# A change to a kernel

A Trainium2 kernel in Tile. Each change is traced through the code before it is run; then its result is given, and at the end why.

## The inputs

From the reference program:

~~~python
kernel_name = 'mk_seq_postln_d1_jaxref_r4_7253f3'
~~~

The reference program's inputs, by name, type and shape:

~~~text
L0_attn_x: float32 [8, 1024, 256]
L0_attn_Wq: float32 [256, 256]
L0_attn_bq: float32 [256]
L0_attn_Wk: float32 [256, 256]
L0_attn_bk: float32 [256]
L0_attn_Wv: float32 [256, 256]
L0_attn_bv: float32 [256]
L0_attn_Wo: float32 [256, 256]
L0_attn_bo: float32 [256]
L0_attn_ln_g: float32 [256]
L0_attn_ln_b: float32 [256]
L0_ffn_ln1_g: float32 [256]
L0_ffn_ln1_b: float32 [256]
L0_ffn_w1: float32 [1024, 256]
L0_ffn_b1: float32 [1024]
L0_ffn_ln2_g: float32 [1024]
L0_ffn_ln2_b: float32 [1024]
L0_ffn_w2: float32 [256, 1024]
L0_ffn_b2: float32 [256]
~~~

## The kernel

This version passes the check below.

~~~python
from contextlib import ExitStack
import concourse.bass as bass
import concourse.tile as tile
from concourse import mybir
from concourse.masks import make_identity
from concourse._compat import with_exitstack
F32 = mybir.dt.float32
I32 = mybir.dt.int32
F32R = mybir.dt.float32r
AF = mybir.ActivationFunctionType
ALU = mybir.AluOpType
AX = mybir.AxisListType
P = 128
EPS = 1e-5
XBUFS = 9
BANKS = {"tp": 1, "w": 3, "ph": 2, "pf": 2}
LAG = 6
RING = 10
ROUND = 12582912.0
@with_exitstack
def attn_ffn_postln_kernel(
    ctx: ExitStack,
    tc: tile.TileContext,
    x: bass.AP,
    wqkv: bass.AP,
    wo: bass.AP,
    w1: bass.AP,
    w2: bass.AP,
    rows: bass.AP,
    cols: bass.AP,
    out: bass.AP,
):
    nc = tc.nc
    B, N, C = x.shape
    HID = w1.shape[1]
    D = 16
    H = C // D
    KC = C // P
    HC = HID // P
    NT = N // P
    G = 4
    NB = NT // G
    TB = G * P
    const = ctx.enter_context(tc.tile_pool(name="const", bufs=1))
    xpool = ctx.enter_context(tc.tile_pool(name="xpool", bufs=XBUFS))
    small = ctx.enter_context(tc.tile_pool(name="small", bufs=4))
    big = ctx.enter_context(tc.tile_pool(name="big", bufs=1))
    ps = ctx.enter_context(tc.tile_pool(name="ps", bufs=2, space=bass.MemoryType.PSUM))
    wqkv_sb = const.tile([P, KC, 3 * C], F32, name="wqkv_sb")
    wo_sb = const.tile([P, KC, C], F32, name="wo_sb")
    t1 = const.tile([P, KC, HID], F32R, name="t1")
    t2 = const.tile([P, HC, C + 2], F32R, name="t2")
    rows_sb = const.tile([P, 3, C], F32, name="rows_sb")
    cols_sb = const.tile([P, cols.shape[1]], F32, name="cols_sb")
    blocks = [(b, g) for b in range(B) for g in range(NB)]
    xs = {}
    def of_block(dram, i):
        b, g = blocks[i]
        return dram[b].rearrange("(p t) c -> p t c", p=P)[:, g * G : (g + 1) * G, :]
    def load(i):
        if i < len(blocks):
            xs[i] = xpool.tile([P, G, C], F32, tag="x", name=f"x_{i}")
            nc.sync.dma_start(xs[i], of_block(x, i))
    w3 = wqkv.rearrange("(k p) o -> p k o", p=P)
    bkv = const.tile([P, 2 * KC], F32, name="bkv")
    b1 = const.tile([P, HC], F32, name="b1")
    load(0)
    nc.scalar.dma_start(wqkv_sb[:, :, C : 2 * C], w3[:, :, C : 2 * C])
    with nc.allow_non_contiguous_dma("vectors of 512 and 1024"):
        nc.gpsimd.dma_start(bkv, rows[C : 3 * C].rearrange("(i p) -> p i", p=P))
    nc.sync.dma_start(wqkv_sb[:, :, 0:C], w3[:, :, 0:C])
    nc.gpsimd.dma_start(rows_sb[:, 0, :], rows[0:C].partition_broadcast(P))
    load(1)
    nc.sync.dma_start(cols_sb, cols)
    nc.sync.dma_start(wo_sb, wo.rearrange("(k p) o -> p k o", p=P))
    nc.sync.dma_start(wqkv_sb[:, :, 2 * C :], w3[:, :, 2 * C :])
    load(2)
    nc.sync.dma_start(
        rows_sb[:, 1:3, :].rearrange("p a c -> p (a c)"),
        rows[3 * C : 5 * C].partition_broadcast(P),
    )
    with nc.allow_non_contiguous_dma("vectors of 512 and 1024"):
        nc.sync.dma_start(b1, rows[5 * C :].rearrange("(i p) -> p i", p=P))
    bq_b, bo_b, b2_b = rows_sb[:, 0, :], rows_sb[:, 1, :], rows_sb[:, 2, :]
    ln_g, ln_b = cols_sb[:, 0:2], cols_sb[:, 2:4]
    ln1_g, ln1_b = cols_sb[:, 4:6], cols_sb[:, 6:8]
    ln2_g, ln2_b = cols_sb[:, 8:16], cols_sb[:, 16:24]
    ident = const.tile([P, P], F32, name="ident")
    make_identity(nc, ident)
    ones = const.tile([P, P], F32, name="ones")
    nc.vector.memset(ones, 1.0)
    mhalf = const.tile([P, 2 * G], F32, name="mhalf")
    nc.vector.memset(mhalf, -0.5)
    pick = const.tile([2, 2, P], F32, name="pick")
    for i in range(2):
        nc.vector.tensor_scalar(pick[:, i, :], ones[:2, :], ident[:2, i : i + 1], None, ALU.mult)
    mask = const.tile([P, P], F32, name="mask")
    nc.gpsimd.memset(mask, 1.0)
    mask3 = mask.rearrange("p (h d) -> p h d", d=D)
    nc.gpsimd.affine_select(
        out=mask3, in_=mask3, compare_op=ALU.is_ge, fill=0.0, base=0,
        pattern=[[-D, P // D], [0, D]], channel_multiplier=1,
    )
    nc.gpsimd.affine_select(
        out=mask3, in_=mask3, compare_op=ALU.is_ge, fill=0.0, base=D - 1,
        pattern=[[D, P // D], [0, D]], channel_multiplier=-1,
    )
    def finish_all(steps):
        while True:
            try:
                next(steps)
            except StopIteration as end:
                return end.value
    def power(v, name):
        n = v.shape[1]
        y = small.tile([P, 2 * G], F32, tag="ny", name=f"ny_{name}")[:, :n]
        t = small.tile([P, 2 * G], F32, tag="nt", name=f"nt_{name}")[:, :n]
        nc.gpsimd.tensor_tensor(y, v, mhalf[:, :n], ALU.pow)
        yield LAG
        nc.vector.tensor_tensor(t, y, y, ALU.mult)
        yield
        nc.vector.scalar_tensor_tensor(t, t, -0.5, v, ALU.mult, ALU.mult)
        yield
        nc.vector.scalar_tensor_tensor(y, t, 1.5, y, ALU.add, ALU.mult)
        return y
    gs1 = const.tile([P, KC], F32, name="gs1")
    inv2 = const.tile([P, 1], F32, name="inv2")
    bh = const.tile([P, HC], F32, name="bh")
    shift = const.tile([P, 1], F32, name="shift")
    gm = const.tile([P, HC], F32, name="gm")
    g2sum = const.tile([P, C], F32, name="g2sum")
    bout = const.tile([P, C], F32, name="bout")
    w1s, w2s = (
        [big.tile([P, 2 * TB], F32, tag="u", bufs=RING, name=f"{name}_{i}") for i in range(2)]
        for name in ("w1", "w2")
    )
    for k in range(KC):
        nc.sync.dma_start(w1s[k], w1[k * P : (k + 1) * P, :])
    load(3)
    for k in range(2):
        nc.sync.dma_start(
            w2s[k].rearrange("p (j c) -> p j c", c=C),
            w2.rearrange("(j p) c -> p j c", p=P)[:, 4 * k : 4 * k + 4, :],
        )
    for i in range(4, XBUFS):
        load(i)
    def quantise(parts, t_sb, inv, name):
        part = small.tile([P, 2], F32, tag="part", name=f"part_{name}")
        for i, w in enumerate(parts):
            yield
            size = big.tile([P, 2 * TB], F32, tag="u", bufs=RING, name=f"size_{name}_{i}")
            nc.scalar.activation(size, w, AF.Abs, accum_out=part[:, i : i + 1])
        yield
        one = small.tile([P, 1], F32, tag="one", name=f"one_{name}")
        nc.vector.tensor_reduce(one, part, AX.X, ALU.add)
        yield
        total = ps.tile([P, TB], F32, tag="tp", bufs=1, name=f"total_{name}")
        nc.tensor.matmul(total[:, 0:1], ones, one, start=True, stop=True)
        mean = small.tile([P, 1], F32, tag="mean", name=f"mean_{name}")
        nc.vector.tensor_scalar(mean, total[:, 0:1], 1.0 / (C * HID), 1e-5, ALU.mult, ALU.max)
        scale = small.tile([P, 1], F32, tag="scale", name=f"scale_{name}")
        nc.vector.reciprocal(scale, mean)
        nc.vector.reciprocal(inv, scale)
        for i, w in enumerate(parts):
            yield
            nc.scalar.activation(w, w, AF.Copy, scale=scale)
            yield
            for c in range(0, 2 * TB, TB):
                piece = w[:, c : c + TB]
                nc.vector.tensor_scalar(piece, piece, 1.0, ROUND, ALU.min, ALU.add)
                nc.vector.tensor_scalar(t_sb(i, c), piece, -ROUND, -1.0, ALU.add, ALU.max)
                yield
    def rows_of(w, vecs, n, name):
        m = vecs(0).shape[1]
        pr = ps.tile([P, TB], F32, tag="tp", bufs=1, name=f"pr_{name}")
        for j in range(n):
            nc.tensor.matmul(pr[:m, :C], vecs(j), w(j), start=(j == 0), stop=(j == n - 1))
        row = big.tile([P, TB], F32, tag="u", bufs=RING, name=f"row_{name}")[:m, :C]
        nc.vector.tensor_copy(row, pr[:m, :C])
        yield
        pb = ps.tile([P, 2, C], F32, tag="tp", bufs=1, name=f"pb_{name}")
        for i in range(m):
            nc.tensor.matmul(
                pb[:, i, :], pick[:m, i, :], row, start=(i == 0), stop=(i == m - 1),
                skip_group_check=True,
            )
        return pb
    def prepare1():
        inv1 = const.tile([P, 1], F32, name="inv1")
        yield from quantise(w1s, lambda k, c: t1[:, k, c : c + TB], inv1, "w1")
        nc.vector.tensor_scalar(gs1, ln1_g, inv1, None, ALU.mult)
        yield
        pb = ps.tile([P, TB], F32, tag="tp", bufs=1, name="pb1")
        for j in range(HC):
            for k in range(KC):
                nc.tensor.matmul(
                    pb[:, j : j + 1], t1[:, k, j * P : (j + 1) * P].bitcast(F32),
                    ln1_b[:, k : k + 1], start=(j == 0 and k == 0),
                    stop=(j == HC - 1 and k == KC - 1), skip_group_check=True,
                )
        nc.vector.scalar_tensor_tensor(bh, pb[:, 0:HC], inv1, b1, ALU.mult, ALU.add)
    def prepare2():
        yield from quantise(w2s, lambda i, c: t2[:, 4 * i + c // C : 4 * i + c // C + 2, :C], inv2, "w2")
        yield
        gb = cols_sb[:, 8:24].rearrange("p (v j) -> p v j", v=2)
        pg = yield from rows_of(
            lambda j: t2[:, j, :C].bitcast(F32), lambda j: gb[:, :, j], HC, "2"
        )
        nc.vector.tensor_copy(g2sum, pg[:, 0, :])
        nc.vector.scalar_tensor_tensor(bout, pg[:, 1, :], inv2, b2_b, ALU.mult, ALU.add)
        yield
        power = const.tile([P, HC], F32, name="power")
        nc.vector.tensor_scalar(
            power.bitcast(I32), ln2_g.bitcast(I32), -0x800000, None, ALU.bitwise_and
        )
        nc.vector.tensor_scalar(
            gm.bitcast(I32), ln2_g.bitcast(I32), 0x7FFFFF, 0x3F800000,
            ALU.bitwise_and, ALU.bitwise_or,
        )
        inv = const.tile([P, HC], F32, name="inv_gm")
        nc.vector.reciprocal(inv, gm)
        nc.vector.tensor_copy(t2[:, :, C], inv)
        nc.vector.tensor_tensor(t2[:, :, C + 1], inv, t2[:, :, C].bitcast(F32), ALU.subtract)
        for j in range(HC):
            if j % 2 == 0:
                yield
            nc.vector.tensor_scalar(
                t2[:, j, :C], t2[:, j, :C].bitcast(F32), power[:, j : j + 1], None, ALU.mult
            )
    rs2_all = const.tile([P, B * NT], F32, name="rs2_all")
    wo_c = const.tile([P, KC, C], F32, name="wo_c")
    crow = const.tile([P, C], F32, name="crow")
    def prepare0():
        yield
        pc = yield from rows_of(
            lambda k: wo_sb[:, k, :], lambda k: ln_b[:, k : k + 1], KC, "0"
        )
        nc.vector.tensor_tensor(crow, pc[:, 0, :], bo_b, ALU.add)
        yield
        pm = ps.tile([P, TB], F32, tag="tp", bufs=1, name="ps_mean")
        for k in range(KC):
            nc.vector.tensor_scalar(
                wo_c[:, k, :], wo_sb[:, k, :], ln_g[:, k : k + 1], None, ALU.mult
            )
            nc.tensor.matmul(
                pm[:, 0:C], ones, wo_c[:, k, :], start=(k == 0), stop=(k == KC - 1)
            )
        for k in range(KC):
            nc.vector.scalar_tensor_tensor(
                wo_c[:, k, :], pm[:, 0:C], -1.0 / C, wo_c[:, k, :], ALU.mult, ALU.add
            )
    order = ctx.enter_context(tc.manual_schedule())
    xT, q, qT, ekT, ek, pa = {}, {}, {}, {}, {}, {}
    es, mb, z, mx, a0, aT, sT, sm = {}, {}, {}, {}, {}, {}, {}, {}
    ys, mvo = {}, {}
    def x_of(i):
        return xs[i]
    at = ["tp"]
    def bank(name):
        return ps.tile([P, TB], F32, tag=at[0], bufs=BANKS[at[0]], name=name)
    def turned(dst, src, k, name):
        pt = bank(name)
        for t in range(G):
            nc.tensor.transpose(pt[:, t * P : (t + 1) * P], src[:, t, k * P : (k + 1) * P], ident)
        nc.scalar.copy(dst, pt)
    def turn_x(i, k):
        if i >= len(blocks):
            return
        if k == 0:
            xT[i] = big.tile([P, KC, TB], F32, tag="xT", bufs=2, name=f"xT_{i}")
        turned(xT[i][:, k, :], x_of(i), k, f"ptx_{i}_{k}")
    def keys(i, c):
        b, g = blocks[i]
        if g == 0 and c == 0:
            mb[b] = small.tile([P, NB, KC], F32, tag="mb", name=f"mb_{b}")
            z[b] = small.tile([P, NB, KC], F32, tag="z", name=f"z_{b}")
        if c == 0:
            mx[i] = small.tile([P, KC], F32, tag="mx", name=f"mx_{i}")
            ekT[i] = []
        pk = ps.tile([P, TB], F32, tag="w", bufs=3, name=f"pk_{i}_{c}")
        for k in range(KC):
            nc.tensor.matmul(
                pk, wqkv_sb[:, k, C + c * P : C + (c + 1) * P], xT[i][:, k, :],
                start=(k == 0), stop=(k == KC - 1),
            )
        nc.vector.tensor_reduce(mx[i][:, c : c + 1], pk, AX.X, ALU.max)
        ekT[i].append(pk)
    def keys_bias(i):
        b, g = blocks[i]
        nb = small.tile([P, KC], F32, tag="nb", name=f"nb_{i}")
        nc.vector.tensor_tensor(mb[b][:, g, :], mx[i], bkv[:, 0:KC], ALU.add)
        more(1)
        nc.vector.tensor_tensor(nb, bkv[:, 0:KC], mb[b][:, g, :], ALU.subtract)
        mx[i] = nb
    def keys_exp(i):
        b, g = blocks[i]
        dst = big.tile([P, KC, TB], F32, tag="ekT", name=f"ekT_{i}")
        for c in range(KC):
            nc.scalar.activation(
                dst[:, c, :], ekT[i][c], AF.Exp, bias=mx[i][:, c : c + 1],
                accum_out=z[b][:, g, c : c + 1],
            )
        ekT[i] = dst
    def turn_keys(i, t):
        if t == 0:
            ek[i] = big.tile([P, G, C], F32, tag="ek", name=f"ek_{i}")
        pt = bank(f"pte_{i}_{t}")
        for n in range(2):
            for c in range(KC):
                nc.tensor.transpose(
                    pt[:, (n * KC + c) * P : (n * KC + c + 1) * P],
                    ekT[i][:, c, (t + n) * P : (t + n + 1) * P], ident,
                )
        nc.scalar.copy(ek[i][:, t : t + 2, :].rearrange("p t c -> p (t c)"), pt)
    def queries(i, t):
        if t == 0:
            q[i] = big.tile([P, G, C], F32, tag="q", bufs=2, name=f"q_{i}")
        pq = ps.tile([P, 2, C], F32, tag="w", bufs=3, name=f"pq_{i}_{t}")
        for n in range(2):
            for k in range(KC):
                nc.tensor.matmul(
                    pq[:, n, :], xT[i][:, k, (t + n) * P : (t + n + 1) * P],
                    wqkv_sb[:, k, 0:C], start=(k == 0), stop=(k == KC - 1),
                )
        nc.vector.tensor_tensor(
            q[i][:, t : t + 2, :], pq, bq_b.unsqueeze(1).to_broadcast([P, 2, C]), ALU.add
        )
    def heads(i):
        return q[i].rearrange("p t (h d) -> p (t h) d", d=D)
    def queries_max(i):
        qm = small.tile([P, G * H], F32, tag="qm", bufs=2, name=f"qm_{i}")
        nc.vector.tensor_reduce(qm, heads(i), AX.X, ALU.max)
        nc.gpsimd.tensor_tensor(
            heads(i), heads(i), qm.unsqueeze(2).to_broadcast([P, G * H, D]), ALU.subtract
        )
    def queries_exp(i):
        nc.scalar.activation(heads(i), heads(i), AF.Exp)
    def queries_sum(i):
        rq = small.tile([P, G * H], F32, tag="rq", bufs=2, name=f"rq_{i}")
        nc.vector.tensor_reduce(rq, heads(i), AX.X, ALU.add)
        more(1)
        nc.vector.reciprocal(rq, rq)
        nc.gpsimd.tensor_tensor(
            heads(i), heads(i), rq.unsqueeze(2).to_broadcast([P, G * H, D]), ALU.mult
        )
    def turn_queries(i, k):
        if not 0 <= i < len(blocks):
            return
        if k == 0:
            qT[i] = big.tile([P, KC, TB], F32, tag="qT", bufs=2, name=f"qT_{i}")
        turned(qT[i][:, k, :], q[i], k, f"ptq_{i}_{k}")
    def keys_x(i, c):
        if c == 0:
            pa[i] = ps.tile([P, KC, C], F32, tag="w", bufs=3, name=f"pa_{i}")
        for t in range(G):
            nc.tensor.matmul(
                pa[i][:, c, :], ek[i][:, t, c * P : (c + 1) * P], x_of(i)[:, t, :],
                start=(t == 0), stop=(t == G - 1),
            )
    def blocks_sum(b):
        m = small.tile([P, KC], F32, tag="m", name=f"m_{b}")
        nc.vector.tensor_tensor(m, mb[b][:, 0, :], mb[b][:, 1, :], ALU.max)
        e = small.tile([P, NB, KC], F32, tag="e", name=f"e_{b}")
        more(1)
        nc.vector.tensor_tensor(
            e, mb[b], m.unsqueeze(1).to_broadcast([P, NB, KC]), ALU.subtract
        )
        nc.scalar.activation(e, e, AF.Exp)
        es[b] = e, m
    def blocks_weights(b):
        e, m = es[b]
        nc.vector.tensor_tensor(z[b], z[b], e, ALU.mult)
        more(1)
        nc.vector.tensor_tensor(m, z[b][:, 0, :], z[b][:, 1, :], ALU.add)
        more(1)
        nc.vector.reciprocal(m, m)
        more(1)
        nc.vector.tensor_tensor(e, e, m.unsqueeze(1).to_broadcast([P, NB, KC]), ALU.mult)
    def first_block(b):
        e, _ = es[b]
        for c in range(KC):
            nc.scalar.activation(
                a0[b][:, c, :], a0[b][:, c, :], AF.Copy, scale=e[:, 0, c : c + 1]
            )
    def second_block(b):
        e, _ = es[b]
        for c in range(KC):
            nc.vector.scalar_tensor_tensor(
                a0[b][:, c, :], pa[2 * b + 1][:, c, :], e[:, 1, c : c + 1], a0[b][:, c, :],
                ALU.mult, ALU.add,
            )
    def state_turn(b):
        pt = bank(f"pta_{b}")
        for k in range(KC):
            for c in range(KC):
                nc.tensor.transpose(
                    pt[:, (k * KC + c) * P : (k * KC + c + 1) * P],
                    a0[b][:, c, k * P : (k + 1) * P], ident,
                )
        aT[b] = big.tile([P, KC, C], F32, tag="aT", name=f"aT_{b}")
        nc.scalar.copy(aT[b].rearrange("p k c -> p (k c)"), pt)
    def state_values(b):
        pst = bank(f"pst_{b}")
        sT[b] = big.tile([P, KC, P], F32, tag="sT", name=f"sT_{b}")
        for c in range(KC):
            for k in range(KC):
                nc.tensor.matmul(
                    pst[:, c * P : (c + 1) * P],
                    wqkv_sb[:, k, 2 * C + c * P : 2 * C + (c + 1) * P],
                    aT[b][:, k, c * P : (c + 1) * P], start=(k == 0), stop=(k == KC - 1),
                )
        for c in range(KC):
            nc.vector.scalar_tensor_tensor(
                sT[b][:, c, :], pst[:, c * P : (c + 1) * P], bkv[:, KC + c : KC + c + 1],
                mask, ALU.add, ALU.mult,
            )
    def state_out(b, c):
        if c == 0:
            sm[b] = big.tile([P, KC, P + C], F32, tag="sm", name=f"sm_{b}")
        pm = bank(f"psm_{b}_{c}")
        s0, m0 = (0, P) if c == 0 else (C, 0)
        nc.tensor.transpose(pm[:, s0 : s0 + P], sT[b][:, c, :], ident)
        nc.tensor.matmul(
            pm[:, m0 : m0 + C], sT[b][:, c, :], wo_c[:, c, :], start=True, stop=True
        )
        nc.scalar.copy(sm[b][:, c, :], pm[:, 0 : P + C])
    def attend(i, t):
        if not 0 <= i < len(blocks):
            return
        b, g = blocks[i]
        if t == 0:
            mvo[i] = small.tile([P, G, 2], F32, tag="mvo", name=f"mvo_{i}")
            ys[i] = big.tile([P, G, C], F32, tag="y", bufs=3, name=f"y_{i}")
        po = bank(f"po_{i}_{t}")
        for c in range(KC):
            nc.tensor.matmul(
                po[:, c * P : c * P + P + C], qT[i][:, c, t * P : (t + 1) * P],
                sm[b][:, c, :], start=(c == 0), stop=(c == KC - 1), skip_group_check=True,
            )
        o = big.tile([P, KC, P], F32, tag="o", bufs=4, name=f"o_{i}_{t}")
        nc.scalar.copy(o, po.rearrange("p (i c) -> p i c", c=P)[:, 0:4:3, :])
        nc.scalar.copy(ys[i][:, t, :], po[:, P : P + C])
        st = small.tile([P, 6], F32, tag="sto", name=f"sto_{i}_{t}")
        def rest():
            nc.vector.bn_stats(st, o.rearrange("p i c -> p (i c)"))
            yield
            nc.vector.bn_aggr(mvo[i][:, t, :], st)
        soon.append([rest(), 0])
    def norm(i):
        v = small.tile([P, 2 * NT], F32, tag="nv", name=f"nvo_{i}")[:, :G]
        nc.vector.tensor_scalar(v, mvo[i][:, :, 1], EPS, None, ALU.add)
        rs = yield from power(v, f"o_{i}")
        yield
        mv = small.tile([P, G, 2], F32, tag="mvy", name=f"mvy_{i}")
        for t in range(G):
            x_t = x_of(i)[:, t, :]
            nc.vector.scalar_tensor_tensor(
                x_t, ys[i][:, t, :], rs[:, t : t + 1], x_t, ALU.mult, ALU.add
            )
            yield
            st = small.tile([P, 6], F32, tag="st", name=f"st_y_{i}_{t}")
            nc.vector.bn_stats(st, x_t)
            yield
            nc.vector.bn_aggr(mv[:, t, :], st)
            yield
        v = small.tile([P, 2 * NT], F32, tag="nv", name=f"nvy_{i}")[:, : 2 * G]
        nc.vector.tensor_scalar(v[:, :G], mv[:, :, 1], EPS, None, ALU.add)
        yield
        nc.vector.tensor_scalar(v[:, G:], mv[:, :, 1], 1.0 + EPS, EPS * EPS, ALU.mult, ALU.add)
        rs = yield from power(v, f"y_{i}")
        yield
        sh = small.tile([P, G], F32, tag="shy", name=f"shy_{i}")
        nc.vector.scalar_tensor_tensor(sh, mv[:, :, 0], -1.0, rs[:, :G], ALU.mult, ALU.mult)
        rs2 = rs2_all[:, i * G : (i + 1) * G]
        yield
        nc.vector.tensor_tensor(rs2, rs[:, G:], rs[:, :G], ALU.mult)
        yield
        nc.vector.tensor_tensor(rs2, rs2, v[:, :G], ALU.mult)
        for t in range(G):
            applies.append((x_of(i)[:, t, :], sh[:, t : t + 1], rs[:, t : t + 1]))
    h0, hT, ph, u, sq, sqs, sums, sn, pf, mv, rs, sc, ms, zs = ({} for _ in range(14))
    def enter(i):
        h0[i] = big.tile([P, G, C], F32, tag="h0", name=f"h0_{i}")
        rs2 = rs2_all[:, i * G : (i + 1) * G]
        nc.gpsimd.tensor_tensor(
            h0[i], x_of(i), rs2.unsqueeze(2).to_broadcast([P, G, C]), ALU.mult
        )
        nc.gpsimd.dma_start(
            x_of(i), bout.unsqueeze(1).to_broadcast([P, G, C]), accum_op=ALU.add
        )
    def turn_input(i, k):
        if k == 0:
            tag = "xT" if i == len(blocks) - 2 else "hT"
            hT[i] = [
                big.tile([P, KC, TB], F32R, tag=tag, bufs=2, name=f"hT_{i}_{n}") for n in range(2)
            ]
        pt = bank(f"pth_{i}_{k}")
        for t in range(G):
            nc.tensor.transpose(
                pt[:, t * P : (t + 1) * P], h0[i][:, t, k * P : (k + 1) * P], ident
            )
        gain, (hi, lo) = gs1[:, k : k + 1], hT[i]
        nc.scalar.activation(hi[:, k, :], pt, AF.Copy, scale=gain)
        nc.vector.scalar_tensor_tensor(
            lo[:, k, :], pt, gain, hi[:, k, :].bitcast(F32), ALU.mult, ALU.subtract
        )
    held = small.tile([P, HC], F32, tag="held", bufs=1, name="held")
    def make_shift():
        one = small.tile([P, 1], F32, tag="one", name="one_shift")
        nc.scalar.activation(held, bh, AF.Gelu, accum_out=one)
        pk = ps.tile([P, TB], F32, tag="tp", bufs=1, name="pshift")
        nc.tensor.matmul(pk[:, 0:1], ones, one, start=True, stop=True)
        nc.vector.tensor_scalar(shift, pk[:, 0:1], -1.0 / HID, None, ALU.mult)
    def hidden(n):
        i, j = n // HC, n % HC
        ph[n] = ps.tile([P, TB], F32, tag="ph", bufs=2, name=f"ph_{n}")
        for s in range(2):
            for k in range(KC):
                nc.tensor.matmul(
                    ph[n], t1[:, k, j * P : (j + 1) * P], hT[i][s][:, k, :],
                    start=(s == 0 and k == 0), stop=(s == 1 and k == KC - 1),
                )
        nc.scalar.activation(ph[n], ph[n], AF.Gelu, bias=bh[:, j : j + 1])
        u[n] = big.tile([P, 2, TB], F32R, tag="u", bufs=RING, name=f"u_{n}")
        nc.scalar.activation(u[n][:, 0, :], ph[n], AF.Copy, scale=gm[:, j : j + 1])
        if n == 0:
            make_shift()
        if j == 0:
            sums[i] = big.tile([P, 2, TB], F32, tag="sums", bufs=2, name=f"sums_{i}")
        if j % 2 == 0:
            sq[i] = sums[i] if j == 0 else big.tile(
                [P, 2, TB], F32, tag="sq", bufs=2, name=f"sq_{n}"
            )
        sqs[n] = sq[i][:, j % 2, :]
        nc.scalar.activation(sqs[n], ph[n], AF.Square, bias=shift)
    def lower(n):
        i, j = n // HC, n % HC
        nc.vector.scalar_tensor_tensor(
            u[n][:, 1, :], ph[n], gm[:, j : j + 1], u[n][:, 0, :].bitcast(F32),
            ALU.mult, ALU.subtract,
        )
        if i < len(blocks) - 2:
            if j % 2 == 1 and j > 1:
                nc.gpsimd.dma_start(sums[i], sq[i], accum_op=ALU.add)
        elif j > 0:
            add_squares(n - 1)
            if j == HC - 1:
                add_squares(n)
    def add_squares(n):
        i, j = n // HC, n % HC
        if j > 0:
            nc.vector.tensor_tensor(sums[i][:, 0, :], sums[i][:, 0, :], sqs[n], ALU.add)
    def sum_halves(i):
        if i >= len(blocks) - 2:
            return
        nc.gpsimd.dma_start(sums[i][:, 0, :], sums[i][:, 1, :], accum_op=ALU.add)
    def sum_squares(i):
        pq = bank(f"psq_{i}").rearrange("p (t c) -> p t c", t=G)
        for t in range(G):
            nc.tensor.transpose(pq[:, t, :], sums[i][:, 0, t * P : (t + 1) * P], ident)
        sn[i] = small.tile([P, G], F32, tag="sn", name=f"sn_{i}")
        nc.vector.tensor_reduce(sn[i], pq, AX.X, ALU.add)
    def product(n, m):
        i, j = n // HC, n % HC
        if j == 0:
            tag = "w" if m == 1 and i > len(blocks) - 4 else "pf"
            pf[i, m] = [
                ps.tile([P, TB], F32, tag=tag, bufs=BANKS[tag], name=f"pf_{i}_{2 * m + t}")[:, : C + 2]
                for t in range(2)
            ]
        for t in range(2):
            for s in range(2):
                nc.tensor.matmul(
                    pf[i, m][t], u[n][:, s, (2 * m + t) * P : (2 * m + t + 1) * P], t2[:, j, :],
                    start=(j == 0 and s == 0), stop=(j == HC - 1 and s == 1),
                )
        if j == HC - 1:
            if m == 0:
                while behind:
                    more(1)
                zs[i] = big.tile([P, G, C + 2], F32, tag="z", name=f"z_{i}")
            for t in range(2):
                nc.scalar.copy(zs[i][:, 2 * m + t, :], pf[i, m][t])
            if i == len(blocks) - 1:
                (later if m else behind).append([rest(i, (2 * m, 2 * m + 2)), 0])
    def scales(i, tiles):
        lo, hi = tiles
        n = G if lo == 0 and i > 0 else 0
        v = small.tile([P, 2 * G], F32, tag="nv", name=f"nv_f_{i}_{lo}")[:, : n + hi - lo]
        if n:
            nc.vector.tensor_scalar(v[:, :n], mv[i - 1][:, :, 1], EPS, None, ALU.add)
            yield
        total = small.tile([P, G], F32, tag="total", name=f"total_{i}_{lo}")[:, : hi - lo]
        nc.vector.tensor_reduce(total, zs[i][:, lo:hi, C : C + 2], AX.X, ALU.add)
        yield
        dev = small.tile([P, G], F32, tag="dev", name=f"dev_{i}_{lo}")[:, : hi - lo]
        nc.vector.tensor_scalar(dev, total, 1.0 / HID, shift, ALU.mult, ALU.add)
        yield
        nc.vector.scalar_tensor_tensor(dev, dev, -1.0, dev, ALU.mult, ALU.mult)
        yield
        nc.vector.scalar_tensor_tensor(
            v[:, n:], sn[i][:, lo:hi], 1.0 / HID, dev, ALU.mult, ALU.add
        )
        yield
        nc.vector.tensor_scalar(v[:, n:], v[:, n:], EPS, EPS, ALU.add, ALU.max)
        r = yield from power(v, f"f_{i}_{lo}")
        if n:
            rs[i - 1] = r[:, :n]
        yield
        if lo == 0:
            sc[i] = small.tile([P, G], F32, tag="sc", name=f"sc_{i}")
            ms[i] = small.tile([P, G], F32, tag="ms", name=f"ms_{i}")
        nc.vector.tensor_scalar(sc[i][:, lo:hi], r[:, n:], inv2, None, ALU.mult)
        yield
        nc.vector.scalar_tensor_tensor(
            ms[i][:, lo:hi], total, -1.0 / HID, sc[i][:, lo:hi], ALU.mult, ALU.mult
        )
    def rest(i, tiles):
        lo, hi = tiles
        yield from scales(i, tiles)
        if lo == 0:
            if i > 0:
                finish(i - 1, rs[i - 1])
            mv[i] = small.tile([P, G, 2], F32, tag="mvf", name=f"mvf_{i}")
        for t in range(lo, hi):
            x_t = x_of(i)[:, t, :]
            yield
            nc.vector.scalar_tensor_tensor(
                x_t, zs[i][:, t, :C], sc[i][:, t : t + 1], x_t, ALU.mult, ALU.add
            )
            yield
            nc.vector.scalar_tensor_tensor(x_t, g2sum, ms[i][:, t : t + 1], x_t, ALU.mult, ALU.add)
        for t in range(lo, hi):
            st = small.tile([P, 6], F32, tag="st", name=f"st_f_{i}_{t}")
            yield
            nc.vector.bn_stats(st, x_of(i)[:, t, :])
            yield
            nc.vector.bn_aggr(mv[i][:, t, :], st)
        if i == len(blocks) - 1:
            yield
            v = small.tile([P, 2 * G], F32, tag="nv", name=f"nv_last_{lo}")[:, : hi - lo]
            nc.vector.tensor_scalar(v, mv[i][:, lo:hi, 1], EPS, None, ALU.add)
            r = yield from power(v, f"last_{lo}")
            sh = small.tile([P, G], F32, tag="sh", name=f"sh_{i}_{lo}")[:, : hi - lo]
            nc.vector.scalar_tensor_tensor(sh, mv[i][:, lo:hi, 0], -1.0, r, ALU.mult, ALU.mult)
            for t in range(lo, hi):
                x_t = x_of(i)[:, t, :]
                nc.scalar.activation(
                    x_t, x_t, AF.Identity, bias=sh[:, t - lo : t - lo + 1],
                    scale=r[:, t - lo : t - lo + 1],
                )
            nc.sync.dma_start(of_block(out, i)[:, lo:hi, :], x_of(i)[:, lo:hi, :])
    def finish(i, rs):
        sh = small.tile([P, G], F32, tag="sh", name=f"sh_{i}")
        nc.vector.scalar_tensor_tensor(sh, mv[i][:, :, 0], -1.0, rs, ALU.mult, ALU.mult)
        for t in range(G):
            x_t = x_of(i)[:, t, :]
            nc.gpsimd.tensor_scalar(
                x_t, x_t, rs[:, t : t + 1], sh[:, t : t + 1], ALU.mult, ALU.add
            )
        nc.sync.dma_start(of_block(out, i), x_of(i))
        load(i + XBUFS)
    def preparations():
        yield from prepare0()
        yield from prepare1()
        yield from prepare2()
    prep, applies = preparations(), []
    soon, behind, later = [], [], []
    low = []
    def more(n):
        for _ in range(n):
            done = False
            for queue in (soon, behind, later):
                while queue and not done:
                    steps, wait = queue[0]
                    if wait > 0:
                        break
                    wait = next(steps, soon)
                    if wait is soon:
                        queue.pop(0)
                        continue
                    queue[0][1] = wait or 0
                    done = True
                if done:
                    break
            passed()
    def passed():
        for queue in (soon, behind, later):
            if queue:
                queue[0][1] -= 1
    def apply(n):
        for _ in range(n):
            if applies:
                x_t, sh, rs = applies.pop(0)
                nc.scalar.activation(x_t, x_t, AF.Identity, bias=sh, scale=rs)
    ORDER = {
        "early": """
            q0 m q2 qm m k0 m st0 k1 kb m st1/w m p m st2 tq0 st3/w m p m ke bs tx0 m a/w m
            tq1/ph a/w p m tx1/ph a/w m te0 qe en m te2/ph m x0 m qs bw p a/w m ti0/tp m x1 cr m
            ti1/ph m
        """,
        "mid": """
            H q0 m H q2 qm m H A k0 m st0 sq/w H A k1 kb m H A st1/w m p H A m st2 H A tq0 st3/w
            m p H A m ke bs tx0 m a/w A m tq1/ph a/w p A m tx1/ph a/w m te0 qe en B m B te2/ph m
            B x0 m qs bw p B a/w m B ti0/tp B m x1 cr m B ti1/ph B m sh
        """,
        "16": """
            H m H m H A m st0 sq/w H A m H A st1/w m p H A m st2 H A tq0 st3/w m p H A m m a/w
            a/w A m tq1/ph a/w a/w p A m a/w a/w m en B m B m B m p B a/w a/w m B ti0/tp B m m B
            ti1/ph B m sh
        """,
        "17": """
            m4 H m4 H sq m4 H A B m4 H A B m4 H A B m4 H A B p en m4 H A B p m4 H A B p m4 A B m4
            A B sh ti0 m4 ti1 m4
        """,
        "18": """
            m4 H m4 H sq m4 H A B m4 H A B m4 H A B m4 H A B p en m4 H A B p m4 H A B p m4 A B m4
            A B sh ti0 m4 ti1 m4
        """,
        "19": """
            m4 H m4 H sq m4 H A B m4 H A B m4 H A B m4 H A B p en m4 H A B p m4 H A sh sq/w B p m4 A B m4 A B ti0 m4 ti1 m4
        """,
        "20": """
            m8 m8
        """,
    }
    count = dict.fromkeys(("H", "A", "B", "sh", "sq", "a", "tq", "en", "ti"), 0)
    def turn(what, n, parts=1):
        k = count[what]
        count[what] += k < n * parts
        return (k // parts, k % parts) if k < n * parts else None
    def piece(what, i):
        NBL, CHUNKS = len(blocks), len(blocks) * HC
        real = i < NBL
        b, g = i // NB, i % NB
        state = g == 0 and 0 < b <= B
        if what == "H":
            one = turn("H", CHUNKS)
            if one:
                assert count["ti"] >= (one[0] // HC + 1) * KC
                hidden(one[0])
                if low:
                    lower(low.pop())
                low.append(one[0])
        elif low:
            lower(low.pop())
        if what in ("A", "B"):
            one = turn(what, CHUNKS)
            if one:
                product(one[0], "AB".index(what))
        elif what[0] == "m":
            more(int(what[1:] or 4))
            next(prep, None)
        elif what == "p":
            apply(1)
        elif what in ("q0", "q2") and real:
            queries(i, int(what[1]))
        elif what == "qm" and real:
            queries_max(i)
        elif what == "qe" and real:
            queries_exp(i)
        elif what == "qs" and real:
            queries_sum(i)
        elif what in ("k0", "k1") and real:
            keys(i, int(what[1]))
        elif what == "kb" and real:
            keys_bias(i)
        elif what == "ke" and real:
            keys_exp(i)
        elif what == "bs" and real and g == 1:
            blocks_sum(b)
        elif what == "bw" and real and g == 1:
            blocks_weights(b)
        elif what in ("te0", "te2") and real:
            turn_keys(i, int(what[2]))
        elif what in ("x0", "x1") and real:
            keys_x(i, int(what[1]))
        elif what == "cr" and real:
            if g == 0:
                a0[b] = big.tile([P, KC, C], F32, tag="a0", bufs=2, name=f"a0_{b}")
                nc.scalar.copy(a0[b], pa[i])
            else:
                first_block(b)
                second_block(b)
            nc.gpsimd.dma_start(
                x_of(i), crow.unsqueeze(1).to_broadcast([P, G, C]), accum_op=ALU.add
            )
        elif what in ("tx0", "tx1"):
            turn_x(i + 1, int(what[2]))
        elif what[:2] == "tq" and i > 0:
            one = turn("tq", NBL, KC)
            if one:
                turn_queries(*one)
        elif what == "st0" and state:
            state_turn(b - 1)
        elif what == "st1" and state:
            state_values(b - 1)
        elif what in ("st2", "st3") and state:
            state_out(b - 1, int(what[2]) - 2)
        elif what == "a" and i > 1:
            one = turn("a", NBL, G)
            if one:
                assert count["tq"] >= (one[0] + 1) * KC
                attend(*one)
                if one[1] == G - 1:
                    later.append([norm(one[0]), 0])
        elif what == "en" and i > 2:
            one = turn("en", NBL)
            if one:
                while later and len(applies) < G:
                    more(1)
                apply(G)
                enter(one[0])
        elif what[:2] == "ti" and i > 2:
            one = turn("ti", NBL, KC)
            if one:
                n = one[0]
                assert count["en"] > n and count["H"] >= (n if n < NBL - 2 else n - 1) * HC
                turn_input(*one)
        elif what == "sh" and i > 3:
            one = turn("sh", NBL)
            if one:
                assert count["H"] - len(low) >= (one[0] + 1) * HC
                sum_halves(one[0])
        elif what == "sq" and i > 4:
            one = turn("sq", NBL)
            if one:
                n = one[0]
                assert count["sh"] > n
                sum_squares(n)
                if n < NBL - 1:
                    assert count["B"] >= (n + 1) * HC
                    behind.append([rest(n, (0, G)), 0])
    turn_x(0, 0)
    turn_x(0, 1)
    last = len(blocks)
    for i in range(last + 5):
        names = {last + k: str(16 + k) for k in range(5)}
        for what in ORDER[names.get(i, "early" if i < 4 else "mid")].split():
            what, _, tag = what.partition("/")
            at[0] = tag or "tp"
            piece(what, i)
        if i == 3:
            for _ in prep:
                pass
    assert all(n == len(blocks) * {"H": HC, "A": HC, "B": HC, "a": G, "tq": KC, "ti": KC}.get(w, 1)
               for w, n in count.items()), count
    while soon or behind or later:
        more(1)
_OUT_SHAPE = (8, 1024, 256)
def kernel(**inputs):
    import numpy as _np
    import concourse.bacc as _bacc
    import concourse.tile as _tile
    from concourse import mybir as _mybir
    from concourse.bass_utils import run_bass_kernel_spmd as _run
    a = {name: _np.asarray(v) for name, v in inputs.items()}
    at = {name[len("L0_attn_"):]: v for name, v in a.items() if name.startswith("L0_attn_")}
    ff = {name[len("L0_ffn_"):]: v for name, v in a.items() if name.startswith("L0_ffn_")}
    laid = {
        "x": at["x"],
        "wqkv": _np.concatenate([at["Wq"].T, at["Wk"].T, at["Wv"].T], axis=1),
        "wo": at["Wo"].T,
        "w1": ff["w1"].T,
        "w2": ff["w2"].T,
        "rows": _np.concatenate([at["bq"], at["bk"], at["bv"], at["bo"], ff["b2"], ff["b1"]]),
        "cols": _np.concatenate(
            [at["ln_g"], at["ln_b"], ff["ln1_g"], ff["ln1_b"], ff["ln2_g"], ff["ln2_b"]]
        ).reshape(-1, 128).T,
    }
    nc = _bacc.Bacc("TRN2", target_bir_lowering=False, num_devices=1)
    arrays, args = {}, []
    for name, v in laid.items():
        v = _np.ascontiguousarray(v)
        arrays[f"in_{name}_dram"] = v
        args.append(nc.dram_tensor(f"in_{name}_dram", v.shape, _mybir.dt.from_np(v.dtype), kind="ExternalInput").ap())
    args.append(nc.dram_tensor("out_0_dram", _OUT_SHAPE, _mybir.dt.float32, kind="ExternalOutput").ap())
    with _tile.TileContext(nc) as tc:
        attn_ffn_postln_kernel(tc, *args)
    r = _run(nc, [arrays], core_ids=[0])
    return r.results[0]["out_0_dram"]
~~~

## The check

Each version is built for the chip and then run in the instruction-level simulator with its race detector on. The run must end, and the outputs must be finite and agree with the reference within bounds. A version can fail by a data race, a semaphore race, a deadlock, NaN or inf, wrong values, a read of memory that it has not written, or a refusal by the build. The simulator fills memory that was never written with NaN and refuses most reads of bytes that still belong to an earlier tile. Tile gives a tile its slot at its first write; tiles of one tag take their slots in the order in which the code first writes them, while other ready work may be reordered; a deadlock over slots is found when the kernel is built.

## Change 1, to the kernel above

~~~diff
--- before.py
+++ after.py
@@ -256,8 +256,11 @@
     def x_of(i):
         return xs[i]
     at = ["tp"]
+    applies, normed = [], set()
+    def bank_of(shape, name):
+        return ps.tile(shape, F32, tag=at[0], bufs=BANKS[at[0]], name=name)
     def bank(name):
-        return ps.tile([P, TB], F32, tag=at[0], bufs=BANKS[at[0]], name=name)
+        return bank_of([P, TB], name)
     def turned(dst, src, k, name):
         pt = bank(name)
         for t in range(G):
@@ -277,7 +280,7 @@
         if c == 0:
             mx[i] = small.tile([P, KC], F32, tag="mx", name=f"mx_{i}")
             ekT[i] = []
-        pk = ps.tile([P, TB], F32, tag="w", bufs=3, name=f"pk_{i}_{c}")
+        pk = bank_of([P, TB], f"pk_{i}_{c}")
         for k in range(KC):
             nc.tensor.matmul(
                 pk, wqkv_sb[:, k, C + c * P : C + (c + 1) * P], xT[i][:, k, :],
@@ -315,7 +318,7 @@
     def queries(i, t):
         if t == 0:
             q[i] = big.tile([P, G, C], F32, tag="q", bufs=2, name=f"q_{i}")
-        pq = ps.tile([P, 2, C], F32, tag="w", bufs=3, name=f"pq_{i}_{t}")
+        pq = bank_of([P, 2, C], f"pq_{i}_{t}")
         for n in range(2):
             for k in range(KC):
                 nc.tensor.matmul(
@@ -351,7 +354,7 @@
         turned(qT[i][:, k, :], q[i], k, f"ptq_{i}_{k}")
     def keys_x(i, c):
         if c == 0:
-            pa[i] = ps.tile([P, KC, C], F32, tag="w", bufs=3, name=f"pa_{i}")
+            pa[i] = bank_of([P, KC, C], f"pa_{i}")
         for t in range(G):
             nc.tensor.matmul(
                 pa[i][:, c, :], ek[i][:, t, c * P : (c + 1) * P], x_of(i)[:, t, :],
@@ -477,7 +480,8 @@
         yield
         nc.vector.tensor_tensor(rs2, rs2, v[:, :G], ALU.mult)
         for t in range(G):
-            applies.append((x_of(i)[:, t, :], sh[:, t : t + 1], rs[:, t : t + 1]))
+            applies.append((i, x_of(i)[:, t, :], sh[:, t : t + 1], rs[:, t : t + 1]))
+        normed.add(i)
     h0, hT, ph, u, sq, sqs, sums, sn, pf, mv, rs, sc, ms, zs = ({} for _ in range(14))
     def enter(i):
         h0[i] = big.tile([P, G, C], F32, tag="h0", name=f"h0_{i}")
@@ -513,7 +517,8 @@
         nc.vector.tensor_scalar(shift, pk[:, 0:1], -1.0 / HID, None, ALU.mult)
     def hidden(n):
         i, j = n // HC, n % HC
-        ph[n] = ps.tile([P, TB], F32, tag="ph", bufs=2, name=f"ph_{n}")
+        at[0] = "tp" if i > len(blocks) - 4 and n % 3 == 2 else "ph"
+        ph[n] = bank(f"ph_{n}")
         for s in range(2):
             for k in range(KC):
                 nc.tensor.matmul(
@@ -539,7 +544,7 @@
             u[n][:, 1, :], ph[n], gm[:, j : j + 1], u[n][:, 0, :].bitcast(F32),
             ALU.mult, ALU.subtract,
         )
-        if i < len(blocks) - 2:
+        if i < len(blocks) - 1:
             if j % 2 == 1 and j > 1:
                 nc.gpsimd.dma_start(sums[i], sq[i], accum_op=ALU.add)
         elif j > 0:
@@ -549,9 +554,10 @@
     def add_squares(n):
         i, j = n // HC, n % HC
         if j > 0:
-            nc.vector.tensor_tensor(sums[i][:, 0, :], sums[i][:, 0, :], sqs[n], ALU.add)
+            engine = nc.gpsimd if j < HC - 2 else nc.vector
+            engine.tensor_tensor(sums[i][:, 0, :], sums[i][:, 0, :], sqs[n], ALU.add)
     def sum_halves(i):
-        if i >= len(blocks) - 2:
+        if i == len(blocks) - 1:
             return
         nc.gpsimd.dma_start(sums[i][:, 0, :], sums[i][:, 1, :], accum_op=ALU.add)
     def sum_squares(i):
@@ -563,11 +569,10 @@
     def product(n, m):
         i, j = n // HC, n % HC
         if j == 0:
-            tag = "w" if m == 1 and i > len(blocks) - 4 else "pf"
-            pf[i, m] = [
-                ps.tile([P, TB], F32, tag=tag, bufs=BANKS[tag], name=f"pf_{i}_{2 * m + t}")[:, : C + 2]
-                for t in range(2)
-            ]
+            pf[i, m] = []
+            for t in range(2):
+                at[0] = "w" if m == 1 and i > len(blocks) - 4 else "pf"
+                pf[i, m].append(bank(f"pf_{i}_{2 * m + t}")[:, : C + 2])
         for t in range(2):
             for s in range(2):
                 nc.tensor.matmul(
@@ -664,7 +669,7 @@
         yield from prepare0()
         yield from prepare1()
         yield from prepare2()
-    prep, applies = preparations(), []
+    prep = preparations()
     soon, behind, later = [], [], []
     low = []
     def more(n):
@@ -691,7 +696,7 @@
     def apply(n):
         for _ in range(n):
             if applies:
-                x_t, sh, rs = applies.pop(0)
+                _, x_t, sh, rs = applies.pop(0)
                 nc.scalar.activation(x_t, x_t, AF.Identity, bias=sh, scale=rs)
     ORDER = {
         "early": """
@@ -718,7 +723,7 @@
             A B sh ti0 m4 ti1 m4
         """,
         "19": """
-            m4 H m4 H sq m4 H A B m4 H A B m4 H A B m4 H A B p en m4 H A B p m4 H A sh sq/w B p m4 A B m4 A B ti0 m4 ti1 m4
+            m4 H m4 H sq m4 H A B m4 H A B m4 H A B m4 H A B p en m4 H A B p m4 H A sh sq/tp B p m4 A B m4 A B ti0 m4 ti1 m4
         """,
         "20": """
             m8 m8
@@ -807,9 +812,10 @@
         elif what == "en" and i > 2:
             one = turn("en", NBL)
             if one:
-                while later and len(applies) < G:
+                while one[0] not in normed:
                     more(1)
-                apply(G)
+                while any(a[0] <= one[0] for a in applies):
+                    apply(1)
                 enter(one[0])
         elif what[:2] == "ti" and i > 2:
             one = turn("ti", NBL, KC)
@@ -838,7 +844,7 @@
         names = {last + k: str(16 + k) for k in range(5)}
         for what in ORDER[names.get(i, "early" if i < 4 else "mid")].split():
             what, _, tag = what.partition("/")
-            at[0] = tag or "tp"
+            at[0] = tag or ("w" if what in ("q0", "q2", "k0", "k1", "x0") else "tp")
             piece(what, i)
         if i == 3:
             for _ in prep:
~~~

### Trace

1. The diff, hunk by hunk.
 - `applies`, `normed` and `bank_of(shape, name)` are added; `bank` forwards to `bank_of`.
 - `keys`, `queries` and `keys_x` take their PSUM tile under `at[0]` instead of a fixed "w".
 - `norm` stores `i` in each `applies` entry and adds `i` to `normed`.
 - `hidden` sets `at[0]` to "tp" for blocks above 12 when `n % 3 == 2`, else "ph".
 - `lower`, `sum_halves`: block 14 moves to the DMA accumulation. `add_squares` puts j < 6 on GpSimd.
 - `product` sets `at[0]` per tile.
 - `prep` and `apply` follow the new names and tuple.
 - In "19", `sq/w` becomes `sq/tp`.
 - `en` waits on `normed` and drains entries up to its own block.
 - The main loop defaults `q0 q2 k0 k1 x0` to "w".

2. Tags of `queries`, `keys` and `keys_x`. With B = 8 and NB = 2 there are 16 blocks. Could one of these allocate under "tp"? The allocating pieces are `q0`, `q2`, `k0`, `k1` and `x0`, and all carry no suffix in ORDER. `x1` calls `keys_x(i, 1)`, where `if c == 0` skips the allocation. The loop rewrites `at[0]` before every piece, so a value left by `hidden` or `product` does not survive. The `lower` run at the start of a piece allocates nothing. The tags remain "w" with 3 banks, and shapes [P,2,C] and [P,KC,C] are still 2 KiB, one bank. Closed.

3. Does anything call `bank` after `at[0]` changes inside a piece? `make_shift` names "tp" directly. In `product`, `while behind: more(1)` runs `rest`, which takes no PSUM, and `rows_of` and `quantise` name "tp" directly. Total banks: 1 + 3 + 2 + 2 = 8, as before.

4. Can `ph` in the single tp bank cause a cycle? Block 13 runs in "17": n = 104..111, and 104 % 3 = 2 gives tp, then 107 and 110. `ph[104]` is written by TensorE, read and rewritten by ScalarE (`Gelu`, `Copy`, `Square`), and last read by VectorE in `lower(104)`. The next token is `m4`, whose piece first meets `elif low: lower(low.pop())`, so the last reader is emitted before any later tp writer. Then H 105 uses ph and `sq` uses tp for block 12, after everything of 104.
 Middle: "18" has 112..119, tp at 113, 116 and 119. `sq` follows 113, but that piece first runs `lower(113)`. After 119, `A` lowers it, long before `ti0`.
 Last: "19" has 120..127, tp at 122 and 125. The final `sq/tp` comes after 127 (127 % 3 = 1, ph) and after `lower(125)`. Every previous tp tile has its last access emitted first, so there is no slot cycle. `make_shift` at n = 0 lies in block 0, not in this range.

5. GpSimd is now an accessor in `add_squares`. Does it touch PSUM, which the Trainium skill's PSUM page forbids? `sums` and `sqs` are tiles of `big`, SBUF; the `Square` output is written there by ScalarE. The operands are legal fp32. For block 15: lower(121) runs add_squares(120), a no-op at j = 0; lower(122) adds 121 from `sums[:,1,:]` on GpSimd; lower(126) adds 125 on GpSimd; lower(127) adds 126 and 127 on VectorE. The tile dependencies order 125 before 126 across engines. All eight terms reach half 0.
 Does `sq_126` overwrite the slot of `sq_122` too early? The latter's readers are add_squares(122) at lower(123) and add_squares(123) at lower(124), both emitted before hidden(126). GpSimd-to-GpSimd: each core reads the same partitions it wrote, and Tile generates the waits as well.

6. Block 14 by DMA. hidden(112) and hidden(113) fill `sums_14`; lower(115), lower(117) and lower(119) issue `nc.gpsimd.dma_start(sums[i], sq[i], accum_op=ALU.add)`. Could `sq[14]` already name the next pair? In "18" each H is followed by `m4`, `sq` or `A`, which lowers before the next H, so `sq[14]` is still the pair containing n. `sh` in "18" then has count H = 120 and low empty, meeting the assertion; `sum_halves(14)` no longer returns and adds half 1 into half 0. `sq` for 14 in "19" reads half 0 afterwards.
 The DMA page of the Trainium skill warns that accumulating DMAs on the same bytes lose writes unless each waits for the earlier one's semaphore. All name the tile `sums_14`, so their read-write overlaps receive Tile's waits. Issuer is GpSimd, as that page requires for accumulate. `lower` and `sum_halves` use the same bound (i < 15), so the halves are neither lost nor counted twice.
 Slots: `sums_15` needs the place of `sums_13`, whose transposes came at `sq` in "18". `sq` has two slots, and each DMA reader is emitted before the pair two later is written. Dependencies all point backwards in emission order.

7. `en`. Could `while one[0] not in normed` spin? `attend(i, 3)` appends `norm(i)` to `later`. Block 0 is attended in i = 2 and entered in i = 3. By i = 15 there are 14·4 = 56 turns, so block 13 is queued before `en` 13 in "16". The eight `a` of "16" queue 14 and 15 for `en` in "17" and "18". `more` advances or decrements waits every call, and `soon` and `behind` empty, so the loop ends.
 Draining: `apply(1)` pops in FIFO order, and entries are appended in norm order, so all four of block i go before `enter(i)` reads x. The tuple unpacks to four names matching the append.

8. Can the changed pace of `later` exhaust a tag? `y` has three slots: `ys[15]` needs norm(12), forced by `en` 12 in i = 15. `ys[14]` needs norm(11), also done. `ny` has four slots: pending entries pin the y result of one or two norms, plus the current power result in `later` and the one in `behind`. At the tail, norm(14) is fully drained at `en` 14, while norm(15) is the last, so at most y_14, y_15 and one `rest` result coexist up to `en` 15; after it only `rest` results remain, at most the one in `behind` and the one in `later`. `shy` and `mvy` pin fewer. `x`: finish(k) is emitted in `rest(k+1)`, drained from `behind` by A with j = 7 in iteration k+6, while x_{k+9} is read by `tx0` in k+8; `en` does not enter this.
 `bout` and `gs1`: `prep` advances only in `m` pieces, not in `more`, so their write order relative to `en` 0 in i = 3 is unchanged.

9. `sq/tp` in "19": block 15 holds two "w" banks for m = 1; moving psq to tp leaves the third free. Its reader `tensor_reduce` follows at once.

10. Weighing. No step leaves a fault. The riskiest new access is `ph[n]` in the one-slot tp bank; `elif low: lower(low.pop())` closes it, because it emits the last reader before any other tp tile. Second is the block 14 accumulation, closed by the matching bounds in `lower` and `sum_halves`. The forecast is a pass, with some doubt left over slot counts in the shifted queues.

Verdict before the run: it passes the check (chance of passing: 88 in 100).

### Result

The version passed the check.

## Why change 1 passed

A near version deadlocked:

~~~text
DeadlockException: Deadlock detected!
Tile pst_0_480 (needed by I-482, InstMatmult from kernel.py::410) is waiting for a slot of tag 'v' of pool 'ps' (bufs=2); all of that tag's slots are held by pk_2_0_462, pk_2_1_473.
If the tiles on a line above must be live at the same time, raise bufs= for their tag or give some of them another tag.
  line 882, in kernel: with _tile.TileContext(nc) as tc:
~~~

From that version to this one (the hunks that bear on the fault; 3 others are left out):

~~~diff
--- before.py
+++ after.py
@@ -14,5 +14,5 @@
 EPS = 1e-5
 XBUFS = 9
-BANKS = {"tp": 1, "w": 1, "v": 2, "ph": 2, "pf": 2}
+BANKS = {"tp": 1, "w": 3, "ph": 2, "pf": 2}
 LAG = 6
 RING = 10
@@ -699,16 +701,16 @@
     ORDER = {
         "early": """
-            q0/v m q2/w qm m k0/v m st0 k1/v kb m st1/v m p m st2 tq0 st3/v m p m ke bs tx0 m a/w m
-            tq1/ph a/v p m tx1/ph a/v m te0 qe en m te2/ph m x0/v m qs bw p a/w m ti0/tp m x1/v cr m
+            q0 m q2 qm m k0 m st0 k1 kb m st1/w m p m st2 tq0 st3/w m p m ke bs tx0 m a/w m
+            tq1/ph a/w p m tx1/ph a/w m te0 qe en m te2/ph m x0 m qs bw p a/w m ti0/tp m x1 cr m
             ti1/ph m
         """,
         "mid": """
-            H q0/v m H q2/w qm m H A k0/v m st0 sq/v H A k1/v kb m H A st1/v m p H A m st2 H A tq0 st3/w
-            m p H A m ke bs tx0 m a/v A m tq1/ph a/v p A m tx1/ph a/w m te0 qe en B m B te2/ph m
-            B x0/v m qs bw p B a/v m B ti0/tp B m x1/v cr m B ti1/ph B m sh
+            H q0 m H q2 qm m H A k0 m st0 sq/w H A k1 kb m H A st1/w m p H A m st2 H A tq0 st3/w
+            m p H A m ke bs tx0 m a/w A m tq1/ph a/w p A m tx1/ph a/w m te0 qe en B m B te2/ph m
+            B x0 m qs bw p B a/w m B ti0/tp B m x1 cr m B ti1/ph B m sh
         """,
         "16": """
-            H m H m H A m st0 sq/v H A m H A st1/w m p H A m st2 H A tq0 st3/v m p H A m m a/v
-            a/w A m tq1/ph a/v a/v p A m a/w a/v m en B m B m B m p B a/v a/w m B ti0/tp B m m B
+            H m H m H A m st0 sq/w H A m H A st1/w m p H A m st2 H A tq0 st3/w m p H A m m a/w
+            a/w A m tq1/ph a/w a/w p A m a/w a/w m en B m B m B m p B a/w a/w m B ti0/tp B m m B
             ti1/ph B m sh
         """,
@@ -843,5 +845,5 @@
         for what in ORDER[names.get(i, "early" if i < 4 else "mid")].split():
             what, _, tag = what.partition("/")
-            at[0] = tag or "tp"
+            at[0] = tag or ("w" if what in ("q0", "q2", "k0", "k1", "x0") else "tp")
             piece(what, i)
         if i == 3:
~~~

The fragile place is the interval from `keys` to `keys_exp`. `keys(i, 0)` and `keys(i, 1)` each leave a PSUM tile that `keys_exp` must still read. In "early" and "mid", `st1` and `st3` come before `ke`, so state tiles need room beside both `pk` tiles.

In the near version "v" had two banks, and `k0/v`, `k1/v` and `st1/v` all drew on it. The message names this: `pst_0` waits for a slot of 'v' (bufs=2) held by `pk_2_0` and `pk_2_1`. Their last reader, the `Exp`, is emitted only at `ke`. ScalarE also has `nc.scalar.copy(sm[b][:, c, :], ...)` from `st2` and `st3` ahead of it, and that copy needs `sT`, hence `pst_0`. That this queue order closes the cycle is likely; the message prints only the slot wait.

In the passing version `BANKS` gives "w" three banks, the main loop sends `k0` and `k1` to "w" by default, and ORDER has `st1/w`. Two banks hold `pk`. The third serves `sq/w`, then `st1/w`, then `st3/w`, each with its reader already emitted before the next allocation; `a/w` comes after `ke`. Both versions use eight banks, so the split decides, not the total. The deciding rule, more live tiles than slots of one tag, comes from the message and code.

On a chip. No chip run of this version is shown, and a pass in the simulator leaves that open.

The trace in hindsight. The forecast was right. Step 2 decided it: it showed that the five pieces keep "w" with 3 banks. It never counted `pk` tiles held across `st1/w` and `st3/w`, the place where the near version broke, so that risk was closed only through unchanged tags.

Step 8's "`prep` advances only in `m` pieces" leaves out the main loop's `for _ in prep:` at the end of i = 3, which by then has nothing left to advance.

The result settles that Tile finds no slot cycle, including step 8's doubt over the shifted queues, whose `ny` count was informal.

To carry over. When PSUM tiles are moved between tags, count for each tag the tiles whose last reader is not yet emitted at every new allocation. Here both `pk` tiles stay live until `ke`, so the tag shared with `st1` needs a third slot, even though the total is eight banks either way.
